# A change to a kernel

A Trainium2 kernel in raw Bass. Each change is traced through the code before it is run; then its result is given, and at the end why.

## The inputs

The reference program's inputs, by name, type and shape:

~~~text
x: float32 [1250, 768]
src: int32 [20000]
dst: int32 [20000]
edge_type_3: int32 [20000]
L0_gnn_W: float32 [768, 768]
L0_gnn_b: float32 [768]
L1_gnn_W1: float32 [3, 768, 768]
L1_gnn_q1: float32 [768, 4]
L1_gnn_k1: float32 [768, 4]
L1_gnn_b1: float32 [768]
L1_gnn_W2: float32 [3, 768, 768]
L1_gnn_q2: float32 [768, 1]
L1_gnn_k2: float32 [768, 1]
L1_gnn_b2: float32 [768]
~~~

## The kernel

This version passes the check below. Parts that the changes do not touch are left out, as marked.

~~~python
from contextlib import ExitStack
import concourse.bass as bass
from concourse import mybir
ALU = mybir.AluOpType
ACT = mybir.ActivationFunctionType
AX = mybir.AxisListType
F32 = mybir.dt.float32
BF16 = mybir.dt.bfloat16
F16 = mybir.dt.float16
I32 = mybir.dt.int32
ds = bass.ds
P = 128
N = 1250
E = 20000
D = 768
R = 3
NT = (N + P - 1) // P
NP_ = NT * P
KT = D // P
LAST = N - (NT - 1) * P
EP, EC = 125, 160
assert EP * EC == E
PAIR = 2 * P
MAXPAIRS = (E + NT * (PAIR - 1)) // PAIR
PAIRS_STEP = 3
NPAIR = R * NT * PAIRS_STEP
KB = 2 * PAIRS_STEP
SPREAD = 4
SPREAD_BANK = 2
MAX_AT = (1, 3, 5, 7, 8, 9)
MAX_STEPS = (R - 1) * len(MAX_AT)
SQ, SM = 32, 8
assert MAX_STEPS >= NT and len(MAX_AT) % 2 == 0
assert NPAIR >= MAXPAIRS + 2
T = 2 * NPAIR
HALF = D // 2
RING = 3
ROW = D + 4
ROUND = 12582912.0
NEG = -1.5e38
EPS_LN = 1e-5
EPS_Z = 1e-16
SLOPE = 0.2
def gnn_kernel(nc, x, src, dst, edge_type, W0, b0, W1, q1, k1, b1, W2, q2, k2, b2, out, debug=None):
    HEADS = {1: 4, 2: 1}
    Wd = {1: W1, 2: W2}
    qd = {1: q1, 2: q2}
    kd = {1: k1, 2: k2}
    bd = {0: b0, 1: b1, 2: b2}
    WIDTH = {0: D + 1, 1: D + HEADS[1], 2: D + HEADS[2]}
    rows = {l: nc.dram_tensor(f"rows{l}", [NP_ if l == 0 else R * NP_, WIDTH[l]], F32).ap() for l in (0, 1, 2)}
    keys = {l: nc.dram_tensor(f"keys{l}", [R * NP_, HEADS[l]], F32).ap() for l in (1, 2)}
    with ExitStack() as ctx:
        def sb(name, shape, dt=F32):
            return ctx.enter_context(nc.sbuf_tensor(name, shape, dt))
        def sem(name):
            return ctx.enter_context(nc.semaphore(name))
        ps = ctx.enter_context(nc.psum_tensor("ps", [P, 8, 512], F32))
# ... lines 59 to 61 left out
        wreg = sb("wreg", [P, 2, KT, D])
        hw0 = wreg[:, :, :, :].rearrange("p a k d -> p (a k d)")[:, 0:NT * D].rearrange("p (t d) -> p t d", t=NT)
        stT = sb("stT", [P, (T + 2 * (SPREAD - 1)) * P], BF16)
        ring = sb("ring", [P, 2 * RING, ROW])
        ringf = ring[:, :, :].rearrange("p a d -> p (a d)")
        w0s = ringf[:, 0:KT * D].rearrange("p (k d) -> p k d", k=KT)
        hn = sb("hn", [P, 2, D])
        stage = sb("stage", [P, 2, ROW])
        zw = sb("zw", [P, 2, 2, 4, P])
# ... lines 71 to 76 left out
        at = [0]
        def temp(words, dt=F32, parts=P):
            v = stf[0:parts, at[0]:at[0] + words]
            at[0] += words
            assert at[0] <= T * P // 2
            return v if dt == F32 else v.bitcast(dt)
# ... lines 83 to 85 left out
        dloc = temp(EC, F32, EP)
        t_a = temp(EC, F32, EP)
        t_b = temp(EC, F32, EP)
        field1 = temp(EC, F32, EP)
        field2 = temp(EC, F32, EP)
        slot_hi = temp(EC, F32, EP)
        slot_lo = temp(EC, F32, EP)
        bucket = temp(NT * EC // 2, BF16, EP).rearrange("p (j c) -> p j c", j=NT)
        cumA = temp(NT * EC // 2, BF16, EP).rearrange("p (j c) -> p j c", j=NT)
        cumB = temp(NT * EC // 2, BF16, EP).rearrange("p (j c) -> p j c", j=NT)
        wpos = temp(NT * EC, F32, EP).rearrange("p (j c) -> p j c", j=NT)
        upper = temp(P, F32, EP)
        ones = temp(P, F32, EP)
        rowtot = temp(NT, F32, EP)
        PB = 4
        oh_lo = temp(PB * P // 2, F16, EP).rearrange("p (b c) -> p b c", b=PB)
        oh_tg = temp(PB * P // 2, F16, EP).rearrange("p (b c) -> p b c", b=PB)
        oh_hi = temp(PB * T, F16, EP).rearrange("p (b f c) -> p b f c", b=PB, f=2)
        wt = [temp(D) for _ in range(2)]
        iota_f = sb("iota_f", [P, T])
        iota_h = sb("iota_h", [P, T], F16)
        iota_p = sb("iota_p", [P, 1])
        ident = sb("ident", [P, P])
        ident16 = sb("ident16", [P, P], BF16)
        zero16 = sb("zero16", [P, 512], BF16)
        half = sb("half", [P, NT])
        wqk = {l: sb(f"wqk{l}", [P, KT, 2, R * HEADS[l]]) for l in (1, 2)}
        qk = {l: sb(f"qk{l}", [P, KT, 2, HEADS[l]]) for l in (1, 2)}
        al = sb("al", [P, T * 4])
        fields = al[:, 0:2 * T].rearrange("p (f c) -> p f c", f=2)
        t_r = al[:, 2 * T:3 * T]
        t_s = al[:, 3 * T:4 * T]
        tl = sb("tl", [P, T])
        idx0 = sb("idx0", [P, T], I32)
# ... lines 120 to 146 left out
        rz = sb("rz", [P, 4])
        qe = ringf[:, 0:T * R * 4]
        s_x = [sem(f"s_x{i}") for i in range(4)]
        s_edges = sem("s_edges")
        s_w0 = sem("s_w0")
        s_qk = sem("s_qk")
        s_bias = [sem(f"s_bias{i}") for i in range(3)]
        wprep_in = [sem("wprep_in0"), sem("wprep_in1")]
        consts = sem("consts")
        pool_c = sem("pool_c")
        xpad = sem("xpad")
        t_ready, t_free = sem("t_ready"), sem("t_free")
        wt_used = sem("wt_used")
        wq_copied = sem("wq_copied")
        ranks_in, ranks_out = sem("ranks_in"), sem("ranks_out")
        bounds_ready = sem("bounds_ready")
        perm_in, perm_free = sem("perm_in"), sem("perm_free")
# ... lines 164 to 176 left out
        turn = sem("turn")
# ... lines 178 to 204 left out
        al_ready, e_ready = sem("al_ready"), sem("e_ready")
        elu_in, elu_exp = sem("elu_in"), sem("elu_exp")
        rows_go = {l: sem(f"rows_go{l}") for l in (1, 2)}
        o_ready = sem("o_ready")
        s_out = sem("s_out")
        s_dbg = sem("s_dbg")
        NW = 2 * R * KT
        tbank = [2 * (n % 2) for n in range(NW + NT)] + [4 + 2 * (n % 2) for n in range(2 * NT)]
        def tbuf(n):
            return psf[:, tbank[n] * 512:tbank[n] * 512 + D]
        def load_bounds(eng):
            eng.wait_ge(bounds_ready, 1)
            return [0] + [eng.value_load(bounds[0:1, j:j + 1], min_val=j, max_val=MAXPAIRS) for j in range(1, NT + 1)]
# ... lines 218 to 220 left out
        def _(sp):
            for a, v in enumerate((src, dst, edge_type)):
                sp.dma_start(e_i[:, a, :], v.rearrange("(p c) -> p c", p=EP)).then_inc(s_edges, 16)
            for n in range(3):
                sp.dma_start(xs[:, 3 * n:3 * n + 3, :],
                             x[3 * n * P:(3 * n + 3) * P, :].rearrange("(t p) d -> p t d", p=P)).then_inc(s_x[n], 16)
            sp.wait_ge(xpad, 1)
            sp.dma_start(xs[0:LAST, NT - 1, :], x[(NT - 1) * P:N, :]).then_inc(s_x[3], 16)
            for l in (1, 2):
                for a, v in enumerate((qd[l], kd[l])):
                    with nc.allow_non_contiguous_dma(reason="small vectors"):
                        sp.dma_start(qk[l][:, :, a, :], v.rearrange("(t p) h -> p t h", p=P)).then_inc(s_qk, 16)
            sp.dma_start(bias[:, :], bd[0].partition_broadcast(P)).then_inc(s_bias[0], 16)
            n = 0
            for l in (1, 2):
                for r in range(R):
                    if n >= 2:
                        sp.wait_ge(wt_used, (n - 1) * KT)
                    sp.dma_start(wreg[:, n % 2, :, :], Wd[l][r].rearrange("(k p) n -> p k n", p=P)).then_inc(wprep_in[n % 2], 16)
                    n += 1
                    if n == 2:
                        sp.dma_start(w0s, W0.rearrange("(k p) n -> p k n", p=P)).then_inc(s_w0, 16)
            for nt in range(NT):
                sp.wait_ge(hw_ready, 2 * nt + 2)
                sp.dma_start(rows[0][nt * P:(nt + 1) * P, 0:D], hw0[:, nt, :]).then_inc(s_rows0, 16)
            sp.wait_ge(dinv_ready, 1)
            with nc.allow_non_contiguous_dma(reason="one column"):
                sp.dma_start(rows[0].rearrange("(t p) d -> p t d", p=P)[:, :, D:D + 1], dinv[:, :].unsqueeze(2)).then_inc(s_rows0, 16)
            bnd = load_bounds(sp)
            groups = (bnd[NT] + (RING - 1)) // RING
            def relay(l):
                sp.sem_inc(g_in[l], 1)
                with sp.Fori(0, groups) as g:
                    for s in range(2 * RING):
                        sp.wait_ge(g_sem[l][s], 16 * (g + 1))
                        sp.sem_inc(g_in[l], 1)
            relay(0)
            def load_weights(l, r):
                sp.dma_start(wreg[:, r % 2, :, :], Wd[l][r].rearrange("(k p) n -> p k n", p=P)).then_inc(s_wb[l][r % 2], 16)
            sp.wait_ge(x1_ready, NT)
            sp.dma_start(bias[:, :], bd[1].partition_broadcast(P)).then_inc(s_bias[1], 16)
            for l in (1, 2):
                if l == 1:
# ... lines 264 to 269 left out
                for r in range(R):
                    with nc.allow_non_contiguous_dma(reason="rows of keys"):
                        sp.dma_start(keys[l][r * NP_:(r + 1) * NP_, :].rearrange("(t p) h -> p t h", p=P),
                                     kst[:, r, :, 0:HEADS[l]]).then_inc(s_keys, 16)
                for r in range(R):
                    for nt in range(NT):
# ... lines 276 to 282 left out
                        sp.wait_ge(stage_in[l], 4 + 2 * n + 2)
                        sp.dma_start(rows[l][r * NP_ + nt * P:r * NP_ + (nt + 1) * P, :], stage[:, nt % 2, 0:WIDTH[l]]).then_inc(stage_out[l][nt % 2], 16)
                if l == 1:
                    load_weights(2, 0)
                    load_weights(2, 1)
                relay(l)
                if l == 1:
                    sp.wait_ge(hn_ready, 3 * NT)
                    sp.dma_start(bias[:, :], bd[2].partition_broadcast(P)).then_inc(s_bias[2], 16)
            for j in range(NT):
                n = P if j < NT - 1 else LAST
# ... lines 294 to 302 left out
        def _(pool):
            nc.gpsimd.iota(iota_f[:, :], [[1, T]], base=0, channel_multiplier=0, allow_small_or_imprecise_dtypes=True).then_inc(pool_c, 1)
            nc.gpsimd.iota(iota_h[:, :], [[1, T]], base=0, channel_multiplier=0, allow_small_or_imprecise_dtypes=True).then_inc(pool_c, 1)
            nc.gpsimd.iota(iota_p[:, :], [[0, 1]], base=0, channel_multiplier=1, allow_small_or_imprecise_dtypes=True).then_inc(pool_c, 1)
            nc.gpsimd.memset(half[:, :], -0.5).then_inc(pool_c, 1)
            nc.gpsimd.memset(zero16[:, :], 0.0).then_inc(pool_c, 1)
            nc.gpsimd.memset(ones[:, :], 1.0).then_inc(pool_c, 1)
            nc.gpsimd.memset(idxr[:, T:T + KB], 0).then_inc(pool_c, 1)
            pool.wait_ge(pool_c, 7)
            pool.wait_ge(var_ready, 1)
            nc.gpsimd.tensor_tensor(rstd[:, :], vare[:, :], half[:, :], ALU.pow).then_inc(rstd_ready, 1)
            pool.wait_ge(deg_ready, 1)
            nc.gpsimd.tensor_tensor(dinv[:, :], deg[:, :], half[:, :], ALU.pow).then_inc(dinv_ready, 1)
            bnd = load_bounds(pool)
            groups = (bnd[NT] + (RING - 1)) // RING
            def gather_rows(l, idx, ix0):
                with pool.Fori(0, groups) as g:
                    pool.wait_ge(g_in[l], 2 * RING * g + 1)
                    nc.gpsimd.tensor_copy(idxs[:, :], idx[:, ds(g * (2 * RING), 2 * RING)]).then_inc(ix, 1)
                    pool.wait_ge(ix, g + (ix0 + 1))
                    pool.sem_inc(turn, 1)
                    for s in range(2 * RING):
                        if s % 2 == 0:
                            pool.wait_ge(w_used[l], g * (2 * RING) + (s + 2))
                            pool.sem_inc(turn, 1)
                        nc.gpsimd.indirect_dma_start(ring[:, s, 0:WIDTH[l]], None, rows[l], bass.IndirectOffsetOnAxis(idxs[:, s:s + 1], 0)).then_inc(g_sem[l][s], 16)
            pool.wait_ge(slots_ready, 1)
            pool.wait_ge(s_rows0, 16 * (NT + 1))
            gather_rows(0, idx0, 0)
            pool.wait_ge(var_ready, 2)
            nc.gpsimd.tensor_tensor(rstd[:, :], vare[:, :], half[:, :], ALU.pow).then_inc(rstd_ready, 1)
            ix_count = groups
            kix_count = 0
            for l in (1, 2):
                H = HEADS[l]
                batches2 = (bnd[NT] + (2 * PAIRS_STEP - 1)) // (2 * PAIRS_STEP)
                def ask_keys(hf, batch, n):
                    nc.gpsimd.tensor_copy(kidx[:, hf, :], idxr[:, ds(batch * KB, KB)]).then_inc(k_ix, 1)
                    pool.wait_ge(k_ix, n)
                    pool.sem_inc(turn, 1)
                    for s in range(KB):
                        nc.gpsimd.indirect_dma_start(kb[:, hf, s, 0:H], None, keys[l], bass.IndirectOffsetOnAxis(kidx[:, hf, s:s + 1], 0)).then_inc(k_in[l][hf], 16)
                def score(hf, g):
                    batch = 2 * g + hf
                    pool.wait_ge(k_in[l][hf], 16 * KB * g + 16 * KB)
                    nc.gpsimd.tensor_tensor(atmp[:, 0:KB * H].rearrange("p (c h) -> p c h", h=H), qs[:, ds(batch * (KB * H), KB * H)].rearrange("p (c h) -> p c h", h=H), kb[:, hf, :, 0:H], ALU.add).then_inc(k_used[l], 1)
                    pool.wait_ge(k_used[l], batch + 1)
                    nc.gpsimd.tensor_scalar(btmp[:, 0:KB * H], atmp[:, 0:KB * H], 0.0, SLOPE, ALU.min, ALU.mult).then_inc(b_used[l], 1)
                    nc.gpsimd.tensor_scalar(ctmp[:, 0:KB * H], atmp[:, 0:KB * H], 0.0, None, ALU.max).then_inc(b_used[l], 1)
                    pool.wait_ge(b_used[l], 2 * batch + 2)
                    nc.gpsimd.tensor_tensor(al[:, ds(batch * (KB * H), KB * H)], btmp[:, 0:KB * H], ctmp[:, 0:KB * H], ALU.add).then_inc(al_step[l], PAIRS_STEP)
                    pool.wait_ge(al_step[l], PAIRS_STEP * batch + PAIRS_STEP)
                pool.wait_ge(s_keys, 16 * R * l)
                ask_keys(0, 0, kix_count + 1)
                pool.wait_ge(qs_ready, l)
                with pool.Fori(0, batches2) as g:
                    ask_keys(1, 2 * g + 1, kix_count + (2 * g + 2))
                    score(0, g)
                    ask_keys(0, 2 * g + 2, kix_count + (2 * g + 3))
                    score(1, g)
                pool.wait_ge(k_in[l][0], 16 * KB * batches2 + 16 * KB)
                kix_count = kix_count + (2 * batches2 + 1)
                for hf in range(2):
                    pool.wait_ge(stage_out[l][hf], 16 * R * NT // 2)
                pool.wait_ge(rows_go[l], 1)
                gather_rows(l, idxr, ix_count)
                ix_count = ix_count + groups
        @block.scalar
        def _(act):
            def copy_t(n, out_ap, func=ACT.Copy):
                act.wait_ge(t_ready, n + 1)
                return nc.scalar.activation(out_ap, tbuf(n), func)
            for n in range(NW):
                if n >= 2:
                    act.wait_ge(wt_used, n - 1)
                copy_t(n, wt[n % 2]).then_inc(t_free, 1)
            for l in (1, 2):
                act.wait_ge(wt_used, l * R * KT)
                nc.scalar.activation(wqk[l][:, :, :, :],
                                     ps[:, 3 + l, 0:KT * 2 * R * HEADS[l]].rearrange("p (k a q) -> p k a q", k=KT, a=2), ACT.Copy).then_inc(wq_copied, 1)
            for nt in range(NT):
                n = NW + nt
                copy_t(n, hT[:, :, nt * P:(nt + 1) * P], ACT.Relu).then_inc(t_free, 1)
                if nt >= 1:
                    for h in range(2):
                        act.wait_ge(p_ready, 2 * (nt - 1) + h + 1)
                        nc.scalar.activation(hw0[:, nt - 1, h * HALF:(h + 1) * HALF], ps[:, 4 + h, 0:HALF], ACT.Copy).then_inc(hw_ready, 1)
            for h in range(2):
                act.wait_ge(p_ready, 2 * (NT - 1) + h + 1)
                nc.scalar.activation(hw0[:, NT - 1, h * HALF:(h + 1) * HALF], ps[:, 4 + h, 0:HALF], ACT.Copy).then_inc(hw_ready, 1)
            bnd = load_bounds(act)
            act.wait_ge(perm_in, EC)
            for k in range(2 * (SPREAD - 1)):
                nc.scalar.activation(stT[:, ds(bnd[NT] * PAIR + k * P, P)], zero16[:, 0:P], ACT.Copy).then_inc(st_tail, 1)
            with act.Fori(0, bnd[NT]) as i:
                act.wait_ge(st_ready, i + 2)
                nc.scalar.activation(stT[:, ds(i * PAIR, PAIR)], ps[:, ds(i % 2 + 6, 1), 0:P].bitcast(BF16), ACT.Copy).then_inc(st_copied, 1)
            for l in (1, 2):
                H = HEADS[l]
                if l == 1:
                    for nt in range(NT):
                        copy_t(NW + NT + nt, hT[:, :, nt * P:(nt + 1) * P], ACT.Relu).then_inc(t_free, 1)
                for r in range(R):
                    for nt in range(NT):
                        b = nt % 2
                        if r * NT + nt >= 2:
                            act.wait_ge(stage_out[l][b], r * (16 * NT // 2) + 16 * (nt // 2))
                        for h in range(2):
                            act.wait_ge(p_ready, r * (2 * NT) + (2 * NT * (1 + R * (l - 1)) + 2 * nt + h + 1))
                            if H == 4:
                                o = stage[:, b, h * 2 * (HALF // 2 + 1):(h + 1) * 2 * (HALF // 2 + 1)].rearrange("p (a c) -> p a c", a=2)[:, :, 0:HALF // 2]
                                i_ = ps[:, 2 * b + h, 0:HALF].rearrange("p (a c) -> p a c", a=2)
                            else:
                                o = stage[:, b, h * HALF:(h + 1) * HALF]
                                i_ = ps[:, 2 * b + h, 0:HALF]
                            nc.scalar.activation(o, i_, ACT.Copy).then_inc(stage_in[l], 1)
                act.wait_ge(al_ready, l)
                nc.scalar.activation(al[:, 0:T * H], me[:, 0:T * H], ACT.Exp).then_inc(e_ready, 1)
                if l == 1:
                    for j in range(NT):
                        act.wait_ge(elu_in, j + 1)
                        nc.scalar.activation(etmp[:, :], etmp[:, :], ACT.Exp).then_inc(elu_exp, 1)
                        if j >= 1:
                            copy_t(NW + 2 * NT + j - 1, hT[:, :, (j - 1) * P:j * P]).then_inc(t_free, 1)
                    copy_t(NW + 3 * NT - 1, hT[:, :, (NT - 1) * P:NT * P]).then_inc(t_free, 1)
        @block.vector
        def _(dve):
            chain = [0]
            def link(ins):
                chain[0] += 1
                ins.then_inc(dve_c, 1)
                dve.wait_ge(dve_c, chain[0])
            V = nc.vector
            V.memset(xs[96:P, NT - 1, :], 0.0).then_inc(xpad, 1)
            dve.wait_ge(pool_c, 7)
            V.tensor_scalar(ident[:, :], iota_f[:, 0:P], iota_p[:, 0:1], None, ALU.is_equal).then_inc(consts, 1)
            V.tensor_scalar(ident16[:, :], iota_f[:, 0:P], iota_p[:, 0:1], None, ALU.is_equal).then_inc(consts, 1)
            V.tensor_scalar(upper[:, :], iota_f[0:EP, 0:P], iota_p[0:EP, 0:1], None, ALU.is_gt).then_inc(consts, 1)
            V.memset(stage[:, :, :], 1.0).then_inc(consts, 1)
            dve.wait_ge(s_edges, 48)
            link(V.tensor_copy(e_f, e_i))
            link(V.tensor_scalar(t_a, e_f[:, 1, :], 1.0 / P, -(P / 2 - 0.5) / P, ALU.mult, ALU.add))
            link(V.tensor_scalar(t_b, t_a, ROUND, None, ALU.add))
            link(V.tensor_scalar(dtile, t_b, -ROUND, None, ALU.add))
            link(V.scalar_tensor_tensor(dloc, dtile, -float(P), e_f[:, 1, :], ALU.mult, ALU.add))
# ... lines 448 to 458 left out
            cum = a
            V.tensor_copy(rowtot, cum[:, :, EC - 1]).then_inc(ranks_in, 1)
            dve.wait_ge(ranks_out, 1)
            link(V.tensor_scalar(cnt[:, :], ps[:, 7, NT:2 * NT], 1.0 / PAIR, (PAIR / 2 - 0.5) / PAIR, ALU.mult, ALU.add))
            link(V.tensor_scalar(tot[:, :], cnt[:, :], ROUND, None, ALU.add))
# ... lines 464 to 475 left out
            link(V.tensor_tensor(wpos, wpos, bucket, ALU.mult))
            link(V.tensor_reduce(t_a, wpos.rearrange("p j c -> p c j"), AX.X, ALU.add))
            link(V.tensor_scalar(t_b, t_a, 1.0 / P, -(P / 2 - 0.5) / P, ALU.mult, ALU.add))
            link(V.tensor_scalar(t_b, t_b, ROUND, None, ALU.add))
            link(V.tensor_scalar(slot_hi, t_b, -ROUND, None, ALU.add))
            link(V.scalar_tensor_tensor(slot_lo, slot_hi, -float(P), t_a, ALU.mult, ALU.add))
            dve.wait_ge(ranks_out, 1)
            def moments(j):
                V.bn_stats(stats[:, 0, :], xs[:, j, 0:HALF])
                link(V.bn_stats(stats[:, 1, :], xs[:, j, HALF:D]))
                link(V.bn_aggr(mv[:, j, :], stats[:, :, :].rearrange("p a c -> p (a c)")))
            for j in range(NT):
                if j % 3 == 0:
                    dve.wait_ge(s_x[j // 3], 16)
                if j == NT - 1:
                    dve.wait_ge(xpad, 1)
                moments(j)
            V.tensor_scalar(vare[:, :], mv[:, :, 1], EPS_LN, None, ALU.add).then_inc(var_ready, 1)
            dve.wait_ge(rstd_ready, 1)
            def edge_columns(c0):
                for b in range(PB):
                    dve.wait_ge(perm_free, c0 + (b + 1))
                    V.tensor_scalar(oh_lo[:, b, :], iota_h[0:EP, 0:P], slot_lo[:, ds(c0 + b, 1)], None, ALU.is_equal)
                    V.tensor_scalar(oh_tg[:, b, :], iota_h[0:EP, 0:P], dloc[:, ds(c0 + b, 1)], None, ALU.is_equal)
                    V.tensor_scalar(oh_hi[:, b, 0, :], iota_h[0:EP, :], slot_hi[:, ds(c0 + b, 1)], field1[:, ds(c0 + b, 1)], ALU.is_equal, ALU.mult)
                    V.tensor_scalar(oh_hi[:, b, 1, :], iota_h[0:EP, :], slot_hi[:, ds(c0 + b, 1)], field2[:, ds(c0 + b, 1)], ALU.is_equal, ALU.mult).then_inc(perm_in, 1)
            for j in range(NT):
                if j >= 2:
                    dve.wait_ge(t_ready, NW + j - 1)
                V.tensor_scalar(hn[:, j % 2, :], xs[:, j, :], mv[:, j, 0:1], rstd[:, j:j + 1], ALU.subtract, ALU.mult).then_inc(hn_ready, 1)
                with dve.Fori(j * (EC // NT // PB), (j + 1) * (EC // NT // PB)) as c:
                    edge_columns(PB * c)
            dve.wait_ge(perm_free, EC + PB)
            V.tensor_scalar(deg[:, :], ps[:, 7, 0:NT], 1.0, None, ALU.add).then_inc(deg_ready, 1)
            link(V.tensor_copy(fields[:, :, :], ps[:, 6, 0:2 * T].rearrange("p (f c) -> p f c", f=2)))
            link(V.tensor_scalar(t_s[:, :], fields[:, 0, :], -1.0, 0.0, ALU.add, ALU.max))
            V.tensor_copy(idx0[:, :], t_s[:, :])
            link(V.tensor_scalar(t_r[:, :], fields[:, 1, :], 1.0 / P, -(P / 2 + 0.5) / P, ALU.mult, ALU.add))
# ... lines 514 to 525 left out
            def finish0(j):
                dve.wait_ge(w_used[0], 2 * bnd[j + 1] + 2 * RING)
                if j == 0:
                    dve.wait_ge(dinv_ready, 1)
                    dve.wait_ge(s_bias[0], 16)
                bk = 2 * (j % 2)
                link(V.scalar_tensor_tensor(etmp[:, :].rearrange("p (a c) -> p a c", a=2), hw0[:, j, :].rearrange("p (a c) -> p a c", a=2), dinv[:, j:j + 1], ps[:, bk:bk + 2, 0:HALF], ALU.mult, ALU.add))
                dve.sem_inc(acc_free[0], 1)
                link(V.scalar_tensor_tensor(xs[:, j, :], etmp[:, :], dinv[:, j:j + 1], xs[:, j, :], ALU.mult, ALU.add))
                V.tensor_tensor(xs[:, j, :], xs[:, j, :], bias[:, :], ALU.add).then_inc(x1_ready, 1)
                dve.wait_ge(x1_ready, j + 1)
                moments(j)
            for j in range(NT):
                with dve.Fori(bnd[j], bnd[j + 1]) as i:
                    for b in range(2):
                        t = 2 * i + b
                        if b == 0:
                            dve.wait_ge(st_ready, i + 1)
                        V.tensor_scalar(s16[:, b, :], iota_h[:, 0:P], tl[:, ds(t, 1)], None, ALU.is_equal).then_inc(o16_in, 1)
                        dve.wait_ge(g_in[0], t + 2)
                        dve.wait_ge(w_used[0], t + (2 * RING - 1))
                        V.tensor_scalar(zw[:, 0, b, 0, :], iota_f[:, 0:P], tl[:, ds(t, 1)], ring[:, ds((i % RING) * 2 + b, 1), D:D + 1].rearrange("p a c -> p (a c)"), ALU.is_equal, ALU.mult).then_inc(w_in[0], 1)
                if j >= 1:
                    finish0(j - 1)
            finish0(NT - 1)
            V.tensor_scalar(vare[:, :], mv[:, :, 1], EPS_LN, None, ALU.add).then_inc(var_ready, 1)
            def spread_banks(width, stride):
                per = 512 // stride
                for a in range(-(-NPAIR // per)):
                    n = min(per, NPAIR - a * per)
                    c = (SPREAD_BANK + a) * 512
                    v = psf[:, c:c + n * stride].rearrange("p (i x) -> p i x", x=stride)[:, :, 0:2 * width]
                    yield 2 * a * per, 2 * n, v
            for l in (1, 2):
                H = HEADS[l]
                if l == 1:
                    dve.wait_ge(rstd_ready, 2)
                    for j in range(NT):
                        dve.wait_ge(t_ready, NW + NT + j - 1)
                        V.tensor_scalar(hn[:, j % 2, :], xs[:, j, :], mv[:, j, 0:1], rstd[:, j:j + 1], ALU.subtract, ALU.mult).then_inc(hn_ready, 1)
                if l == 2:
                    dve.wait_ge(s_keys, 16 * R)
# ... lines 568 to 590 left out
                def maxima(j):
                    bk = 4 + 2 * (j % 2)
                    dve.wait_ge(z_done[l], j + 1)
                    V.tensor_reduce(mx[:, j, 0:H], psf[:, bk * 512:bk * 512 + 2 * H * P].rearrange("p (b h e) -> p h b e", b=2, h=H), AX.XY, ALU.max).then_inc(z_read[l], 1)
                def mask(i, b):
                    V.tensor_scalar(negm[:, ds(i % 2, 1), b, :].rearrange("p a c -> p (a c)"), iota_f[:, 0:P], tl[:, ds(2 * i + b, 1)], NEG, ALU.not_equal, ALU.mult).then_inc(nm_step[l], 1)
                dve.sem_inc(m_chain[l], 1)
                for b in range(2):
                    V.tensor_scalar(negm[:, 0, b, :], iota_f[:, 0:P], tl[:, b:b + 1], NEG, ALU.not_equal, ALU.mult).then_inc(nm_step[l], 1)
                for j in range(NT):
                    run = zw[:, j % 2, :, 0:H, :]
# ... lines 602 to 634 left out
                def finish(j):
# ... lines 636 to 639 left out
                    W = HALF // 2 + 1
                    if l == 1:
                        zs = ps[:, bk:bk + 2, 0:2 * W].rearrange("p a (b c) -> p a b c", b=2)[:, :, :, W - 1]
                        link(V.tensor_scalar(z[:, 0:4].rearrange("p (a b) -> p a b", a=2), zs, EPS_Z, None, ALU.add))
                        link(V.reciprocal(rz[:, :], z[:, :]))
                        dve.wait_ge(t_ready, NW + 2 * NT + j - 1)
                        for h in range(4):
                            o = slice(h * (D // 4), (h + 1) * (D // 4))
# ... lines 648 to 673 left out
        def _(pe):
            mm = nc.tensor.matmul
            def transposes(n, tile):
                for k in range(KT):
                    last = nc.tensor.transpose(tbuf(n)[:, k * P:(k + 1) * P], tile(k), ident[:, :])
                last.then_inc(t_ready, 1)
            pe.wait_ge(consts, 4)
            pe.wait_ge(s_qk, 64)
            tiles = [(l, r, k) for l in (1, 2) for r in range(R) for k in range(KT)]
            def wq_tile(n):
                l, r, k = tiles[n]
                H = HEADS[l]
                pe.wait_ge(t_free, n + 1)
                o = ps[:, 3 + l, 0:KT * 2 * R * H].rearrange("p (k a r h) -> p k a r h", k=KT, a=2, r=R)[:, k, :, r, :]
                for f in range(KT):
                    last = mm(o, wt[n % 2][:, f * P:(f + 1) * P], qk[l][:, f, :, :], start=(f == 0), stop=(f == KT - 1))
                last.then_inc(wt_used, 1)
            for n, (l, r, k) in enumerate(tiles):
                if n >= 2:
                    pe.wait_ge(t_free, n - 1)
                if k == 0:
                    pe.wait_ge(wprep_in[(n // KT) % 2], 16 * (n // KT // 2 + 1))
                transposes(n, lambda f: wreg[:, (n // KT) % 2, k, f * P:(f + 1) * P])
                if n >= 1:
                    wq_tile(n - 1)
            wq_tile(NW - 1)
            pe.wait_ge(ranks_in, 1)
            mm(ps[:, 7, 0:NT], upper[:, :], rowtot, start=True, stop=True)
            mm(ps[:, 7, NT:2 * NT], ones[:, :], rowtot, start=True, stop=True).then_inc(ranks_out, 1)
            pe.wait_ge(s_w0, 16)
            pe.wait_ge(wq_copied, 2)
            pe.sem_inc(perm_free, PB)
            for nt in range(NT):
                n = NW + nt
                pe.wait_ge(hn_ready, nt + 1)
                pe.wait_ge(t_free, n - 1)
                for k in range(KT):
                    last = nc.tensor.transpose(tbuf(n)[:, k * P:(k + 1) * P], hn[:, nt % 2, k * P:(k + 1) * P], ident[:, :])
                last.then_inc(t_ready, 1)
                if nt == 0:
                    pe.wait_ge(perm_in, 1)
                    mm(ps[:, 6, 0:2 * T], zero16[0:EP, 0:P], zero16[0:EP, 0:2 * T], start=True, stop=False, skip_group_check=True)
                    mm(ps[:, 7, 0:NT], zero16[0:EP, 0:P], zero16[0:EP, 0:NT], start=True, stop=False, skip_group_check=True)
                with pe.Fori(nt * (EC // NT // PB), (nt + 1) * (EC // NT // PB)) as g:
                    c = PB * g
                    for b in range(PB):
                        pe.wait_ge(perm_in, c + (b + 1))
                        mm(ps[:, 6, 0:2 * T], oh_lo[:, b, :], oh_hi[:, b, :, :].rearrange("p f c -> p (f c)"), start=False, stop=False, skip_group_check=True)
                        mm(ps[:, 7, 0:NT], oh_tg[:, b, :], bucket[:, :, ds(c + b, 1)].rearrange("p j c -> p (j c)"), start=False, stop=False, skip_group_check=True).then_inc(perm_free, 1)
                pe.wait_ge(t_free, n + 1)
                for h in range(2):
                    if nt >= 1:
                        pe.wait_ge(hw_ready, 2 * (nt - 1) + h + 1)
                    for k in range(KT):
                        last = mm(ps[:, 4 + h, 0:HALF], hT[:, k, nt * P:(nt + 1) * P], w0s[:, k, h * HALF:(h + 1) * HALF], start=(k == 0), stop=(k == KT - 1))
                    last.then_inc(p_ready, 1)
            bnd = load_bounds(pe)
            def open_acc(l, j):
                if j >= 2:
                    pe.wait_ge(acc_free[l], j - 1)
                for a in range(2):
                    mm(ps[:, 2 * (j % 2) + a, 0:HALF + 2], zero16[:, 0:P], zero16[:, 0:HALF + 2], start=True, stop=False, skip_group_check=True)
            def spread(parts, width, stride, done):
                first = SPREAD_BANK * 512
                for a in range(-(-NPAIR * stride // 512)):
                    mm(psf[:, first + a * 512:first + (a + 1) * 512], zero16[:, 0:P], zero16[:, 0:512], start=True, stop=True)
                for j in range(NT):
                    with pe.Fori(bnd[j], bnd[j + 1], SPREAD) as i:
                        for k in range(2 * SPREAD):
                            for part in range(3):
                                last = mm(psf[:, ds(i * stride + (first + k // 2 * stride + k % 2 * width), width)], stT[:, ds(i * PAIR + k * P, P)], parts[:, j, part, 0:width], start=(part == 0), stop=(part == 2))
                last.then_inc(done, 1)
# ... lines 746 to 761 left out
            for l in (1, 2):
                H = HEADS[l]
                if l == 1:
                    pe.wait_ge(st_copied, bnd[NT] + 2)
                    for nt in range(NT):
# ... lines 767 to 771 left out
                        last.then_inc(t_ready, 1)
                pe.wait_ge(t_free, NW + (l + 1) * NT)
                pe.wait_ge(acc_free[l - 1], NT)
                for nt in range(NT):
# ... lines 776 to 784 left out
                def project(r, nt):
                    for h in range(2):
                        pe.wait_ge(stage_in[l], r * (2 * NT) + (2 * nt + h + 1))
                        for k in range(KT):
                            o = ds(r % 2, 1)
                            last = mm(ps[:, 2 * (nt % 2) + h, 0:HALF], hT[:, k, nt * P:(nt + 1) * P], wreg[:, o, k, h * HALF:(h + 1) * HALF].rearrange("p o c -> p (o c)"), start=(k == 0), stop=(k == KT - 1))
                        last.then_inc(p_ready, 1)
# ... lines 792 to 813 left out
                for j in range(NT + 1):
                    if j < NT:
                        open_acc(l, j)
                        with pe.Fori(bnd[j], bnd[j + 1]) as i:
                            for b in range(2):
# ... lines 819 to 821 left out
                                W = HALF // 2 + 1
# ... lines 823 to 837 left out
_INS = ['x', 'src', 'dst', 'edge_type_3', 'L0_gnn_W', 'L0_gnn_b', 'L1_gnn_W1', 'L1_gnn_q1', 'L1_gnn_k1', 'L1_gnn_b1',
        'L1_gnn_W2', 'L1_gnn_q2', 'L1_gnn_k2', 'L1_gnn_b2']
def kernel(**inputs):
# ... lines 841 to 846 left out
    for name in _INS:
        a = _np.ascontiguousarray(inputs[name])
        arrays[f"in_{name}"] = a
        args.append(nc.dram_tensor(f"in_{name}", a.shape, _mybir.dt.from_np(a.dtype), kind="ExternalInput").ap())
    out = nc.dram_tensor("out_x", (N, D), F32, kind="ExternalOutput").ap()
# ... lines 852 to 855 left out
~~~

## The check

Each version is built for the chip and then run in the instruction-level simulator with its race detector on. The run must end, and the outputs must be finite and agree with the reference within bounds. A version can fail by a data race, a semaphore race, a deadlock, NaN or inf, wrong values, a read of memory that it has not written, or a refusal by the build. The simulator fills memory that was never written with NaN and refuses most reads of bytes that still belong to an earlier tile. The race detector takes semaphore waits and drains, with what follows from them, as order. Queue order serves between TensorE's matmuls and transposes, except in the row-tile case below; on another engine it does not order a compute instruction's write after an earlier compute instruction's read, whatever the distance. It also counts as data races, when nothing orders them, two engines on one PSUM bank and 32-partition quadrant, reads included; two matmuls from different row tiles of one tiling mode into one bank and quadrant; and two Pool instructions in which different Q7 cores both read or both write the same 16 partitions, the cores being counted from each operand's start partition. A wait on an engine's compute instruction covers its earlier compute instructions. Most reads of SBUF or PSUM bytes last written under another tensor's name are refused, padding included.

## Change 1, to the kernel above

~~~diff
--- before.py
+++ after.py
@@ -36,6 +36,8 @@
 HALF = D // 2
 RING = 3
 ROW = D + 4
+GROUPS_W = {3: 2, 7: 2, 11: 1, 14: 1}
+GROUPS_P = (2, 2, 2, 2, 1, 1, 1, 1, 1, 1)
 ROUND = 12582912.0
 NEG = -1.5e38
 EPS_LN = 1e-5
@@ -97,10 +99,11 @@
         upper = temp(P, F32, EP)
         ones = temp(P, F32, EP)
         rowtot = temp(NT, F32, EP)
-        PB = 4
+        PB = 8
         oh_lo = temp(PB * P // 2, F16, EP).rearrange("p (b c) -> p b c", b=PB)
         oh_tg = temp(PB * P // 2, F16, EP).rearrange("p (b c) -> p b c", b=PB)
         oh_hi = temp(PB * T, F16, EP).rearrange("p (b f c) -> p b f c", b=PB, f=2)
+        dcol = temp(PB, F32, EP)
         wt = [temp(D) for _ in range(2)]
         iota_f = sb("iota_f", [P, T])
         iota_h = sb("iota_h", [P, T], F16)
@@ -110,7 +113,8 @@
         zero16 = sb("zero16", [P, 512], BF16)
         half = sb("half", [P, NT])
         wqk = {l: sb(f"wqk{l}", [P, KT, 2, R * HEADS[l]]) for l in (1, 2)}
-        qk = {l: sb(f"qk{l}", [P, KT, 2, HEADS[l]]) for l in (1, 2)}
+        qk1 = sb("qk1", [P, KT, 2, HEADS[1]])
+        qkb = zw[:, :, :, :, :].rearrange("p a b h c -> p (a b h c)")[:, 0:2 * D].rearrange("p (a d) -> p a d", a=2)
         al = sb("al", [P, T * 4])
         fields = al[:, 0:2 * T].rearrange("p (f c) -> p f c", f=2)
         t_r = al[:, 2 * T:3 * T]
@@ -150,6 +154,12 @@
         s_edges = sem("s_edges")
         s_w0 = sem("s_w0")
         s_qk = sem("s_qk")
+        s_qkb = sem("s_qkb")
+        wq2_done = sem("wq2_done")
+        ttr = sem("ttr")
+        tg_in = sem("tg_in")
+        dcol_in = sem("dcol_in")
+        slots_f = sem("slots_f")
         s_bias = [sem(f"s_bias{i}") for i in range(3)]
         wprep_in = [sem("wprep_in0"), sem("wprep_in1")]
         consts = sem("consts")
@@ -208,7 +218,7 @@
         o_ready = sem("o_ready")
         s_out = sem("s_out")
         s_dbg = sem("s_dbg")
-        NW = 2 * R * KT
+        NW = R * KT
         tbank = [2 * (n % 2) for n in range(NW + NT)] + [4 + 2 * (n % 2) for n in range(2 * NT)]
         def tbuf(n):
             return psf[:, tbank[n] * 512:tbank[n] * 512 + D]
@@ -226,20 +236,24 @@
                              x[3 * n * P:(3 * n + 3) * P, :].rearrange("(t p) d -> p t d", p=P)).then_inc(s_x[n], 16)
             sp.wait_ge(xpad, 1)
             sp.dma_start(xs[0:LAST, NT - 1, :], x[(NT - 1) * P:N, :]).then_inc(s_x[3], 16)
-            for l in (1, 2):
-                for a, v in enumerate((qd[l], kd[l])):
-                    with nc.allow_non_contiguous_dma(reason="small vectors"):
-                        sp.dma_start(qk[l][:, :, a, :], v.rearrange("(t p) h -> p t h", p=P)).then_inc(s_qk, 16)
+            for a, v in enumerate((qd[1], kd[1])):
+                with nc.allow_non_contiguous_dma(reason="small vectors"):
+                    sp.dma_start(qk1[:, :, a, :], v.rearrange("(t p) h -> p t h", p=P)).then_inc(s_qk, 16)
+            def prepare_load(l, r, buf):
+                sp.dma_start(wreg[:, buf, :, :], Wd[l][r].rearrange("(k p) n -> p k n", p=P)).then_inc(wprep_in[buf], 16)
+            prepare_load(1, 0, 0)
+            prepare_load(1, 1, 1)
+            for a, v in enumerate((qd[2], kd[2])):
+                sp.dma_start(qkb[:, a, :], v.rearrange("d o -> (d o)").partition_broadcast(P)).then_inc(s_qkb, 16)
             sp.dma_start(bias[:, :], bd[0].partition_broadcast(P)).then_inc(s_bias[0], 16)
-            n = 0
-            for l in (1, 2):
-                for r in range(R):
-                    if n >= 2:
-                        sp.wait_ge(wt_used, (n - 1) * KT)
-                    sp.dma_start(wreg[:, n % 2, :, :], Wd[l][r].rearrange("(k p) n -> p k n", p=P)).then_inc(wprep_in[n % 2], 16)
-                    n += 1
-                    if n == 2:
-                        sp.dma_start(w0s, W0.rearrange("(k p) n -> p k n", p=P)).then_inc(s_w0, 16)
+            sp.wait_ge(wt_used, KT)
+            prepare_load(1, 2, 0)
+            sp.dma_start(w0s, W0.rearrange("(k p) n -> p k n", p=P)).then_inc(s_w0, 16)
+            sp.wait_ge(wt_used, 2 * KT)
+            prepare_load(2, 0, 1)
+            for r in (1, 2):
+                sp.wait_ge(wq2_done, r)
+                prepare_load(2, r, 1)
             for nt in range(NT):
                 sp.wait_ge(hw_ready, 2 * nt + 2)
                 sp.dma_start(rows[0][nt * P:(nt + 1) * P, 0:D], hw0[:, nt, :]).then_inc(s_rows0, 16)
@@ -311,6 +325,17 @@
             pool.wait_ge(pool_c, 7)
             pool.wait_ge(var_ready, 1)
             nc.gpsimd.tensor_tensor(rstd[:, :], vare[:, :], half[:, :], ALU.pow).then_inc(rstd_ready, 1)
+            pool.wait_ge(slots_f, 1)
+            with pool.Fori(0, EC // PB) as g:
+                pool.wait_ge(perm_free, g * PB + 1)
+                nc.gpsimd.tensor_copy(dcol[:, :], dloc[:, ds(g * PB, PB)]).then_inc(dcol_in, 1)
+                pool.wait_ge(dcol_in, g + 1)
+                pool.sem_inc(turn, 1)
+                for b in range(PB):
+                    if b:
+                        pool.wait_ge(perm_free, g * PB + (b + 1))
+                        pool.sem_inc(turn, 1)
+                    nc.gpsimd.tensor_scalar(oh_tg[:, b, :], iota_h[0:EP, 0:P], dcol[:, b:b + 1], None, ALU.is_equal).then_inc(tg_in, 1)
             pool.wait_ge(deg_ready, 1)
             nc.gpsimd.tensor_tensor(dinv[:, :], deg[:, :], half[:, :], ALU.pow).then_inc(dinv_ready, 1)
             bnd = load_bounds(pool)
@@ -347,6 +372,7 @@
                     pool.wait_ge(k_in[l][hf], 16 * KB * g + 16 * KB)
                     nc.gpsimd.tensor_tensor(atmp[:, 0:KB * H].rearrange("p (c h) -> p c h", h=H), qs[:, ds(batch * (KB * H), KB * H)].rearrange("p (c h) -> p c h", h=H), kb[:, hf, :, 0:H], ALU.add).then_inc(k_used[l], 1)
                     pool.wait_ge(k_used[l], batch + 1)
+                    pool.sem_inc(turn, 1)
                     nc.gpsimd.tensor_scalar(btmp[:, 0:KB * H], atmp[:, 0:KB * H], 0.0, SLOPE, ALU.min, ALU.mult).then_inc(b_used[l], 1)
                     nc.gpsimd.tensor_scalar(ctmp[:, 0:KB * H], atmp[:, 0:KB * H], 0.0, None, ALU.max).then_inc(b_used[l], 1)
                     pool.wait_ge(b_used[l], 2 * batch + 2)
@@ -361,6 +387,7 @@
                     ask_keys(0, 2 * g + 2, kix_count + (2 * g + 3))
                     score(1, g)
                 pool.wait_ge(k_in[l][0], 16 * KB * batches2 + 16 * KB)
+                pool.sem_inc(turn, 1)
                 kix_count = kix_count + (2 * batches2 + 1)
                 for hf in range(2):
                     pool.wait_ge(stage_out[l][hf], 16 * R * NT // 2)
@@ -376,10 +403,8 @@
                 if n >= 2:
                     act.wait_ge(wt_used, n - 1)
                 copy_t(n, wt[n % 2]).then_inc(t_free, 1)
-            for l in (1, 2):
-                act.wait_ge(wt_used, l * R * KT)
-                nc.scalar.activation(wqk[l][:, :, :, :],
-                                     ps[:, 3 + l, 0:KT * 2 * R * HEADS[l]].rearrange("p (k a q) -> p k a q", k=KT, a=2), ACT.Copy).then_inc(wq_copied, 1)
+            act.wait_ge(wt_used, NW)
+            nc.scalar.activation(wqk[1][:, :, :, :], ps[:, 4, 0:KT * 2 * R * HEADS[1]].rearrange("p (k a q) -> p k a q", k=KT, a=2), ACT.Copy).then_inc(wq_copied, 1)
             for nt in range(NT):
                 n = NW + nt
                 copy_t(n, hT[:, :, nt * P:(nt + 1) * P], ACT.Relu).then_inc(t_free, 1)
@@ -438,7 +463,6 @@
             V.tensor_scalar(ident[:, :], iota_f[:, 0:P], iota_p[:, 0:1], None, ALU.is_equal).then_inc(consts, 1)
             V.tensor_scalar(ident16[:, :], iota_f[:, 0:P], iota_p[:, 0:1], None, ALU.is_equal).then_inc(consts, 1)
             V.tensor_scalar(upper[:, :], iota_f[0:EP, 0:P], iota_p[0:EP, 0:1], None, ALU.is_gt).then_inc(consts, 1)
-            V.memset(stage[:, :, :], 1.0).then_inc(consts, 1)
             dve.wait_ge(s_edges, 48)
             link(V.tensor_copy(e_f, e_i))
             link(V.tensor_scalar(t_a, e_f[:, 1, :], 1.0 / P, -(P / 2 - 0.5) / P, ALU.mult, ALU.add))
@@ -479,7 +503,7 @@
             link(V.tensor_scalar(t_b, t_b, ROUND, None, ALU.add))
             link(V.tensor_scalar(slot_hi, t_b, -ROUND, None, ALU.add))
             link(V.scalar_tensor_tensor(slot_lo, slot_hi, -float(P), t_a, ALU.mult, ALU.add))
-            dve.wait_ge(ranks_out, 1)
+            dve.sem_inc(slots_f, 1)
             def moments(j):
                 V.bn_stats(stats[:, 0, :], xs[:, j, 0:HALF])
                 link(V.bn_stats(stats[:, 1, :], xs[:, j, HALF:D]))
@@ -492,19 +516,37 @@
                 moments(j)
             V.tensor_scalar(vare[:, :], mv[:, :, 1], EPS_LN, None, ALU.add).then_inc(var_ready, 1)
             dve.wait_ge(rstd_ready, 1)
-            def edge_columns(c0):
-                for b in range(PB):
-                    dve.wait_ge(perm_free, c0 + (b + 1))
-                    V.tensor_scalar(oh_lo[:, b, :], iota_h[0:EP, 0:P], slot_lo[:, ds(c0 + b, 1)], None, ALU.is_equal)
-                    V.tensor_scalar(oh_tg[:, b, :], iota_h[0:EP, 0:P], dloc[:, ds(c0 + b, 1)], None, ALU.is_equal)
-                    V.tensor_scalar(oh_hi[:, b, 0, :], iota_h[0:EP, :], slot_hi[:, ds(c0 + b, 1)], field1[:, ds(c0 + b, 1)], ALU.is_equal, ALU.mult)
-                    V.tensor_scalar(oh_hi[:, b, 1, :], iota_h[0:EP, :], slot_hi[:, ds(c0 + b, 1)], field2[:, ds(c0 + b, 1)], ALU.is_equal, ALU.mult).then_inc(perm_in, 1)
+            def edge_groups(first, count):
+                with dve.Fori(first, first + count) as g:
+                    for b in range(PB):
+                        c = ds(g * PB + b, 1)
+                        dve.wait_ge(perm_free, g * PB + (b + 1))
+                        V.tensor_scalar(oh_lo[:, b, :], iota_h[0:EP, 0:P], slot_lo[:, c], None, ALU.is_equal)
+                        V.tensor_scalar(oh_hi[:, b, 0, :], iota_h[0:EP, :], slot_hi[:, c], field1[:, c], ALU.is_equal, ALU.mult)
+                        V.tensor_scalar(oh_hi[:, b, 1, :], iota_h[0:EP, :], slot_hi[:, c], field2[:, c], ALU.is_equal, ALU.mult).then_inc(perm_in, 1)
+            def prepare(r):
+                dve.wait_ge(wprep_in[1], 16 * (2 + r))
+                if r == 0:
+                    dve.wait_ge(s_qkb, 32)
+                for k in range(KT):
+                    for a in range(2):
+                        n = (r * KT + k) * 2 + a
+                        if n >= 2:
+                            dve.wait_ge(ttr, n - 1)
+                        V.tensor_tensor_reduce(stage[:, a, 0:D], wreg[:, 1, k, :], qkb[:, a, :], 1.0, 0.0, ALU.mult, ALU.add, wqk[2][:, k, a, r:r + 1]).then_inc(ttr, 1)
+                dve.wait_ge(ttr, 2 * KT * (r + 1))
+                dve.sem_inc(wq2_done, 1)
+            sorted_ = sum(GROUPS_W.values())
+            edge_groups(0, sorted_)
             for j in range(NT):
                 if j >= 2:
                     dve.wait_ge(t_ready, NW + j - 1)
                 V.tensor_scalar(hn[:, j % 2, :], xs[:, j, :], mv[:, j, 0:1], rstd[:, j:j + 1], ALU.subtract, ALU.mult).then_inc(hn_ready, 1)
-                with dve.Fori(j * (EC // NT // PB), (j + 1) * (EC // NT // PB)) as c:
-                    edge_columns(PB * c)
+                edge_groups(sorted_, GROUPS_P[j])
+                sorted_ += GROUPS_P[j]
+                if j < R:
+                    prepare(j)
+            V.memset(stage[:, :, :], 1.0)
             dve.wait_ge(perm_free, EC + PB)
             V.tensor_scalar(deg[:, :], ps[:, 7, 0:NT], 1.0, None, ALU.add).then_inc(deg_ready, 1)
             link(V.tensor_copy(fields[:, :, :], ps[:, 6, 0:2 * T].rearrange("p (f c) -> p f c", f=2)))
@@ -677,32 +719,48 @@
                 for k in range(KT):
                     last = nc.tensor.transpose(tbuf(n)[:, k * P:(k + 1) * P], tile(k), ident[:, :])
                 last.then_inc(t_ready, 1)
-            pe.wait_ge(consts, 4)
-            pe.wait_ge(s_qk, 64)
-            tiles = [(l, r, k) for l in (1, 2) for r in range(R) for k in range(KT)]
+            pe.wait_ge(consts, 3)
+            pe.wait_ge(s_qk, 32)
             def wq_tile(n):
-                l, r, k = tiles[n]
-                H = HEADS[l]
+                r, k = n // KT, n % KT
+                H = HEADS[1]
                 pe.wait_ge(t_free, n + 1)
-                o = ps[:, 3 + l, 0:KT * 2 * R * H].rearrange("p (k a r h) -> p k a r h", k=KT, a=2, r=R)[:, k, :, r, :]
+                o = ps[:, 4, 0:KT * 2 * R * H].rearrange("p (k a r h) -> p k a r h", k=KT, a=2, r=R)[:, k, :, r, :]
                 for f in range(KT):
-                    last = mm(o, wt[n % 2][:, f * P:(f + 1) * P], qk[l][:, f, :, :], start=(f == 0), stop=(f == KT - 1))
+                    last = mm(o, wt[n % 2][:, f * P:(f + 1) * P], qk1[:, f, :, :], start=(f == 0), stop=(f == KT - 1))
                 last.then_inc(wt_used, 1)
-            for n, (l, r, k) in enumerate(tiles):
+            def sort_group(g):
+                c = PB * g
+                if g == 0:
+                    pe.wait_ge(perm_in, 1)
+                    mm(ps[:, 6, 0:2 * T], zero16[0:EP, 0:P], zero16[0:EP, 0:2 * T], start=True, stop=False, skip_group_check=True)
+                    mm(ps[:, 7, 0:NT], zero16[0:EP, 0:P], zero16[0:EP, 0:NT], start=True, stop=False, skip_group_check=True)
+                for b in range(PB):
+                    pe.wait_ge(perm_in, c + b + 1)
+                    mm(ps[:, 6, 0:2 * T], oh_lo[:, b, :], oh_hi[:, b, :, :].rearrange("p f c -> p (f c)"), start=False, stop=False, skip_group_check=True)
+                    pe.wait_ge(tg_in, c + b + 1)
+                    mm(ps[:, 7, 0:NT], oh_tg[:, b, :], bucket[:, :, c + b], start=False, stop=False, skip_group_check=True).then_inc(perm_free, 1)
+            sorted_ = 0
+            for n in range(NW):
+                r, k = n // KT, n % KT
                 if n >= 2:
                     pe.wait_ge(t_free, n - 1)
                 if k == 0:
-                    pe.wait_ge(wprep_in[(n // KT) % 2], 16 * (n // KT // 2 + 1))
-                transposes(n, lambda f: wreg[:, (n // KT) % 2, k, f * P:(f + 1) * P])
+                    pe.wait_ge(wprep_in[r % 2], 16 * (r // 2 + 1))
+                transposes(n, lambda f: wreg[:, r % 2, k, f * P:(f + 1) * P])
                 if n >= 1:
                     wq_tile(n - 1)
+                if n == 1:
+                    pe.wait_ge(ranks_in, 1)
+                    mm(ps[:, 7, 0:NT], upper[:, :], rowtot, start=True, stop=True)
+                    mm(ps[:, 7, NT:2 * NT], ones[:, :], rowtot, start=True, stop=True).then_inc(ranks_out, 1)
+                    pe.sem_inc(perm_free, PB)
+                for g in range(GROUPS_W.get(n, 0)):
+                    sort_group(sorted_)
+                    sorted_ += 1
             wq_tile(NW - 1)
-            pe.wait_ge(ranks_in, 1)
-            mm(ps[:, 7, 0:NT], upper[:, :], rowtot, start=True, stop=True)
-            mm(ps[:, 7, NT:2 * NT], ones[:, :], rowtot, start=True, stop=True).then_inc(ranks_out, 1)
             pe.wait_ge(s_w0, 16)
-            pe.wait_ge(wq_copied, 2)
-            pe.sem_inc(perm_free, PB)
+            pe.wait_ge(wq_copied, 1)
             for nt in range(NT):
                 n = NW + nt
                 pe.wait_ge(hn_ready, nt + 1)
@@ -710,16 +768,9 @@
                 for k in range(KT):
                     last = nc.tensor.transpose(tbuf(n)[:, k * P:(k + 1) * P], hn[:, nt % 2, k * P:(k + 1) * P], ident[:, :])
                 last.then_inc(t_ready, 1)
-                if nt == 0:
-                    pe.wait_ge(perm_in, 1)
-                    mm(ps[:, 6, 0:2 * T], zero16[0:EP, 0:P], zero16[0:EP, 0:2 * T], start=True, stop=False, skip_group_check=True)
-                    mm(ps[:, 7, 0:NT], zero16[0:EP, 0:P], zero16[0:EP, 0:NT], start=True, stop=False, skip_group_check=True)
-                with pe.Fori(nt * (EC // NT // PB), (nt + 1) * (EC // NT // PB)) as g:
-                    c = PB * g
-                    for b in range(PB):
-                        pe.wait_ge(perm_in, c + (b + 1))
-                        mm(ps[:, 6, 0:2 * T], oh_lo[:, b, :], oh_hi[:, b, :, :].rearrange("p f c -> p (f c)"), start=False, stop=False, skip_group_check=True)
-                        mm(ps[:, 7, 0:NT], oh_tg[:, b, :], bucket[:, :, ds(c + b, 1)].rearrange("p j c -> p (j c)"), start=False, stop=False, skip_group_check=True).then_inc(perm_free, 1)
+                for g in range(GROUPS_P[nt]):
+                    sort_group(sorted_)
+                    sorted_ += 1
                 pe.wait_ge(t_free, n + 1)
                 for h in range(2):
                     if nt >= 1:
@@ -727,6 +778,7 @@
                     for k in range(KT):
                         last = mm(ps[:, 4 + h, 0:HALF], hT[:, k, nt * P:(nt + 1) * P], w0s[:, k, h * HALF:(h + 1) * HALF], start=(k == 0), stop=(k == KT - 1))
                     last.then_inc(p_ready, 1)
+            assert sorted_ * PB == EC
             bnd = load_bounds(pe)
             def open_acc(l, j):
                 if j >= 2:
~~~

### Trace

1. The hunks, in order.
   - Constants: `GROUPS_W` (sum 6) and `GROUPS_P` (sum 14).
   - Temps: `PB` goes from 4 to 8, which grows `oh_lo`, `oh_tg` and `oh_hi`; `dcol` is new.
   - `qk[l]` becomes `qk1`, and `qkb` is a view of `zw`.
   - New semaphores: `s_qkb`, `wq2_done`, `ttr`, `tg_in`, `dcol_in`, `slots_f`. `ttr` is DVE's own.
   - `NW` goes from 36 to 18.
   - SP: new load order for `wreg`, with layer 2 weights only in half 1.
   - Pool: a new loop writes `dcol` and `oh_tg`; some `turn` increments are added.
   - ACT: one `wqk[1]` copy from bank 4.
   - DVE: the `stage` memset moves later, `edge_groups` loses the `oh_tg` write, and `prepare` computes `wqk[2]`.
   - PE: sort groups run inside the weight loop, on banks 6 and 7.

2. Group counts. 6 + 14 = 20 groups of 8 columns give 160 = `EC`, and Pool runs `EC // PB` = 20 trips. PE's assert closes this.

3. Temp space. The printed temps sum to 1120 + 2400 + 1600 + 256 + 10 + 512 + 512 + 1440 + 8 + 1536 = 9394 words against `T * P // 2` = 11520. Lines 83 to 85 are left out, so the total cannot be formed; three index and field arrays of a few hundred words would fit.

4. Weight halves. `wprep_in[1]` receives 16 for (1,1), then 32, 48 and 64 for (2,0), (2,1) and (2,2). `prepare(r)` waits for `16 * (2 + r)`, which matches. The load of (2,0) waits `wt_used` 12, after PE has transposed tiles 6 to 11 from half 1. (2,1) and (2,2) wait `wq2_done`, which follows `dve.wait_ge(ttr, 2 * KT * (r + 1))`. Half 0: (1,2) waits `wt_used` 6. All agree.

5. Does `hw0` overwrite weights still in use? Half 1 begins at word 4608 = tile 6. ACT writes tile 6 after `p_ready` 13, which follows PE's wait on `hn_ready` 7. DVE issues hn 6 after `prepare(2)` has waited `ttr` 36. Closed.

6. `prepare` itself. Output `stage[:, a, 0:D]` is reused by instruction n after `ttr` n-1, so instruction n-2 is complete. Both SBUF inputs start at partition 0, so the quadrant hazard does not arise. The sum over output columns for row `k*128+p` equals what the transpose and matmul gave. `qkb` takes 1536 of `zw`'s 2048 words, is loaded before `s_qkb` 32, and the `ttr` wait covers its reads before DVE later writes `zw`. The `stage` memset follows those waits; ACT's stage writes come after much later PE work that depends on DVE.

7. Deadlock in the sort. At n = 1 PE waits `ranks_in`, which needs only edges, Pool constants and DVE work. It then raises `perm_free` to 8. DVE's moments need x only; Pool's wait on `var_ready` 1 is met before `edge_groups`. At n = 3 PE takes groups 0 and 1, with DVE and Pool supplying `perm_in` and `tg_in`. At n = 12 PE needs `wprep_in[0]` 32, which SP issues after `wt_used` 6. DVE's `prepare(0)` needs half 1 at 32, issued after `wt_used` 12. No cycle appears.

8. Bank 7. The zeroing matmul of group 0 waits `perm_in` 1. DVE reads of the rank results were linked earlier, so this is ordered. Bank 4 holds only layer 1 scores until `wq_copied` 1, before the first `p_ready` matmuls. The start flags in bank 4 belong to groups that each finish before the next opens.

9. The one-hot buffers. Column c may be written when `perm_free` ≥ c + 1, that is 8 + done ≥ c + 1, so columns through c - 8 are consumed. Slot `b = c % 8` is then free, for DVE and for Pool. PE waits `perm_in` and `tg_in` c + 1 before reading. Closed.

10. Is `dcol` safe between trips? It is one buffer with no second half. Each trip does:
    - `pool.wait_ge(perm_free, g * PB + 1)`;
    - `nc.gpsimd.tensor_copy(dcol[:, :], dloc[:, ds(g * PB, PB)])`, which writes all 8 columns;
    - eight `tensor_scalar` instructions, each reading `dcol[:, b:b + 1]` and incrementing `tg_in`.

    Read after write holds through `pool.wait_ge(dcol_in, g + 1)`. The remaining question is the copy of trip g against the reads of trip g - 1.

11. Trip g = 1: the wait is `perm_free` ≥ 9. PE gave 8 at n = 1, so one column matmul (column 0) meets it. That matmul waited `tg_in` ≥ 1, the completion of Pool's b = 0 instruction in trip 0. Earlier Pool instructions are covered, but b = 1 to 7 come later. Their reads of `dcol[:, 1:8]` have only been issued before the copy.

12. Could some other wait cover them? In trip 0 the waits before b = 1..7 are on `perm_free` 2..8, all met by the initial 8, and say nothing about Pool. No Pool line waits on `tg_in`. `dcol_in` 1 concerns the copy before those reads. `pool.sem_inc(turn, 1)` is a sequencer step; per the Trainium skill's PSUM page, sequencer-only instructions wait for dispatch, not completion, so it gives no fence either.

13. Middle trip g = 10: `perm_free` ≥ 81 means 73 columns done, 0 to 72. The last is b = 0 of trip 9, so columns 73 to 79 are not covered. Last trip g = 19: `perm_free` ≥ 153 means columns 0 to 144, leaving 145 to 151. The gap recurs on every trip from 1 on.

14. Does Pool's queue close it? The check does not take queue order on a non-TensorE engine as ordering a compute instruction's write after an earlier compute instruction's read. The Trainium skill's GPSIMD page adds that completion does not hold back the next Pool instruction. Both operands start at partition 0, so each core touches its own partitions and values may well come out right, but the detector sees a write with unordered reads of the same SBUF words. By contrast `idxs` in `gather_rows` is rewritten only after a `g_in` wait that covers every earlier DMA of the previous group.

15. Remaining places. `slots_f` is a bare `sem_inc` after linked instructions, so `dloc` is complete. The ACT tail of `stT` is written after `perm_in` 160; at about 10000 words it may meet `wt`, whose reads `wt_used` has already covered. The stT body follows `st_ready`, after PE consumed everything `tg_in` counts. The last `dcol` reads are ordered by that.

16. Weighing: counts, halves, banks and deadlock all close. The rewrite of `dcol` does not: from trip 1 the copy follows seven reads that no semaphore orders, on every schedule. The forecast is a data race on `dcol`. The residual doubt is whether the detector credits later `perm_free` increments that happen to have arrived, and the unseen lines.

Verdict before the run: it fails with a data race (chance of passing: 20 in 100).

### Result

The version failed with a data race.

~~~text
RaceCondition: Single-core race (core 0)
WRITE(stT) without proper synchronization with prior op READ(stT) which is Pool instruction #17, but this WRITE is only synchronized with Pool instructions through #16.
Prior Instruction I-485 :  PL TensorScalarPtr out=[dt.float16@stT_set+14164:[[23808, 125], [1, 128]]] in=[dt.float16@iota_h_set:[[180, 125], [1, 128]], dt.float32@stT_set+8971:[[11904, 125], [1, 1]]] op0=AluOpType.is_equal reverse0=False op1=AluOpType.bypass reverse1=False apply_transpose=False is_tensor_scalar_addr=False is_scalar_tensor_tensor=False is_tensor_tensor_scan=False negate_second_output=False  update:S[tg_in]++1
Current Instruction I-469 :  PL TensorCopy out=[dt.float32@stT_set+8970:[[11904, 125], [1, 8]]] in=[dt.float32@stT_set:R[Pool_tmp_474][[11904, 125], [1, 8]]]  update:S[dcol_in]++1
~~~

## Trying a fix

Steps 10 to 14 found this fault. The refused write, I-469, is the `dcol` copy at `stT_set+8970`; the prior read, I-485 at `stT_set+8971`, is the `b = 1` comparison, Pool #17. The `perm_free` wait reaches only #16, `b = 0`. The copy needs all earlier `tg_in` increments.

~~~diff
--- before.py
+++ after.py
@@ -328,4 +328,5 @@
             pool.wait_ge(slots_f, 1)
             with pool.Fori(0, EC // PB) as g:
+                pool.wait_ge(tg_in, g * PB)
                 pool.wait_ge(perm_free, g * PB + 1)
                 nc.gpsimd.tensor_copy(dcol[:, :], dloc[:, ds(g * PB, PB)]).then_inc(dcol_in, 1)
~~~

Before trip g, exactly `g * PB` comparisons have been issued, each raising `tg_in` by one, so the wait covers every read of the old `dcol`. Trip 0 waits for zero. Only Pool raises `tg_in`, and those comparisons precede the wait, so no cycle arises; later increments follow the wait. No space is added. The remaining risk is a second fault in the moved weight preparation or in left-out lines; the printed orders there appear closed. Chance of passing: 81 in 100.

The patched version passed the check.

The pass confirms that waiting for `tg_in` `g * PB` orders the refill of `dcol` after all earlier comparisons; the patched version was not run on a chip. The patch cures the fault with a real completion order. It gives up only the overlap of that copy with the previous trip's comparisons; a second half of `dcol` could keep it. The message does not print which instruction #16 is, so "`b = 0`" is an inference.

## Why change 1 failed

The deciding rule is the check's own: on an engine other than TensorE, queue order does not order a compute instruction's write after an earlier compute instruction's read, so such a refill needs a wait or a drain that covers the last read.

On a chip, by the Trainium skill's GPSIMD page, each core starts the next instruction after finishing its own share. Copy and reads both start at partition 0, so each core meets only its own partitions, and only the checker objects (not run on a chip). The earlier kernel had no `dcol`: DVE read `dloc` directly.

The trace in hindsight. Steps 10 to 14 decided it, and they hold. Step 3 rested on left-out lines for the space total; the printed offset puts `dcol` at 8970, so `wt` ends at 8970 + 8 + 1536 = 10514 of 11520 and the space doubt is settled. The residual doubt in step 16, whether later `perm_free` increments get credit, did not save the version; the message does not show whether any had arrived before the copy.

To carry over. When a loop refills a single buffer that the same queue reads, on any engine but TensorE, check that a wait or a drain before the refill covers the last read of the previous trip and not only the first: a credit given in advance, here 8, shortens what a later count proves.
